# FFN weight hi/lo split moved out of the preamble into the first cross-attention loop, with its own staging buffer, and Pool work reordered

A Trainium2 kernel in raw Bass, reviewed for correctness before it was run.

## The reference

~~~python
import numpy as np
import jax
import jax.numpy as jnp
def _softmax(x, axis=-1):
    return jax.nn.softmax(x, axis=axis)
def _gelu(x):
    return jax.nn.gelu(x, approximate=True)
def _silu(x):
    return jax.nn.silu(x)
def _sigmoid(x):
    return jax.nn.sigmoid(x)
def _layernorm(x, axis=-1, eps=1e-05):
    m = jnp.mean(x, axis=axis, keepdims=True)
    v = jnp.var(x, axis=axis, keepdims=True)
    return (x - m) / jnp.sqrt(v + eps)
def _scatter_add(tgt, idx, src, axis=0):
    return tgt.at[idx].add(src)
def _segment_sum(src, seg, n):
    return jax.ops.segment_sum(src, seg, n)
kernel_name = 'mk_decoder_preln_d1_seqx_r8_1f55f2'
def setup_inputs(seed: int=0):
    np.random.seed(seed)
    _w = jnp.asarray
    def _rec_inputs():
        import jax
        import jax.numpy as jnp
        _rk = jax.random.key(seed)
        x = 7.22e-05 + 1 * jax.random.normal(jax.random.fold_in(_rk, 1), (4, 256, 256), jnp.float32)
        _lenS = 256 - jax.random.randint(jax.random.fold_in(_rk, 7), (4,), 0, max(1, 256 // 4) + 1, jnp.int32)
        _lenS2 = 1601 - jax.random.randint(jax.random.fold_in(_rk, 8), (4,), 0, max(1, 1601 // 4) + 1, jnp.int32)
        _ctx_512P = jax.random.normal(jax.random.fold_in(_rk, 11), (4, 16, 64), jnp.float32)
        _ctx_512c = jax.random.dirichlet(jax.random.fold_in(_rk, 511), 0.3 * jnp.ones((16,), jnp.float32), (4, 1601))
        _ctx_512t = jnp.einsum('bsk,bkd->bsd', _ctx_512c, _ctx_512P)
        _ctx_512t = _ctx_512t * jax.lax.rsqrt(jnp.mean(jnp.square(_ctx_512t)) + 1e-12) * 0.953939
        ctx_512 = -0.000514642 + 1.00011 * (_ctx_512t + 0.3 * jax.random.normal(jax.random.fold_in(_rk, 611), (4, 1601, 64), jnp.float32))
        return (x, ctx_512)
    x, ctx_512 = _rec_inputs()
    def _L0_attn_setup():
        import jax, jax.numpy as jnp
        import numpy as np
        H = 32
        KV = 8
        D = 64
        WIN = 64
        BASE = 10000.0
        def _rope_tables(S):
            inv_freq = 1.0 / BASE ** (jnp.arange(0, D, 2, dtype=jnp.float32) / D)
            t = jnp.arange(S, dtype=jnp.float32)
            freqs = t[:, None] * inv_freq[None, :]
            emb = jnp.concatenate([freqs, freqs], axis=-1)
            return (jnp.cos(emb)[:, None, :], jnp.sin(emb)[:, None, :])
        def _rotate_half(u):
            return jnp.concatenate([-u[..., D // 2:], u[..., :D // 2]], axis=-1)
        key = jax.random.key(seed)
        ks = jax.random.split(key, 5)
        B, S, DIM = (2, 256, 256)
        x = jax.random.normal(ks[0], (B, S, DIM), dtype=jnp.float32)
        wq = jax.random.normal(ks[1], (H * D, DIM), dtype=jnp.float32) * 0.02
        wk = jax.random.normal(ks[2], (KV * D, DIM), dtype=jnp.float32) * 0.02
        wv = jax.random.normal(ks[3], (KV * D, DIM), dtype=jnp.float32) * 0.02
        wo = jax.random.normal(ks[4], (DIM, H * D), dtype=jnp.float32) * 0.02
        return {'x': x, 'wq': wq, 'wk': wk, 'wv': wv, 'wo': wo}
    _L0_attn_all = _L0_attn_setup()
    _L0_attn_in = {k: v for k, v in _L0_attn_all.items() if k in ('wq', 'wk', 'wv', 'wo')}
    del _L0_attn_all
    def _L0_xattn_setup():
        import jax, jax.numpy as jnp
        import numpy as np
        B, S, H, NH, L = (2, 256, 256, 16, 64)
        HD = H // NH
        key = jax.random.key(seed)
        k1, k2, k3, k4, k5 = jax.random.split(key, 5)
        scale = 0.02
        return {'q': jax.random.normal(k1, (B, S, H), dtype=jnp.float32), 'latent_kv': jax.random.normal(k2, (B, S, L), dtype=jnp.float32), 'Wq': jax.random.normal(k3, (H, H), dtype=jnp.float32) * scale, 'Wkv_expand': jax.random.normal(k4, (2 * H, L), dtype=jnp.float32) * scale, 'Wout': jax.random.normal(k5, (H, H), dtype=jnp.float32) * scale}
    _L0_xattn_all = _L0_xattn_setup()
    _L0_xattn_in = {k: v for k, v in _L0_xattn_all.items() if k in ('Wq', 'Wkv_expand', 'Wout')}
    del _L0_xattn_all
    def _L0_ffn_setup():
        import jax, jax.numpy as jnp
        import numpy as np
        def _sparsify_2to4(h):
            B, S, I = h.shape
            g = h.reshape(B, S, I // 4, 4)
            a = jnp.abs(g)
            _, idx = jax.lax.top_k(a, 2)
            pos = jnp.arange(4)
            mask = (pos == idx[..., 0:1]) | (pos == idx[..., 1:2])
            return (g * mask.astype(g.dtype)).reshape(B, S, I)
        key = jax.random.key(seed)
        k1, k2, k3, k4 = jax.random.split(key, 4)
        B, S, H, I = (4, 256, 256, 1024)
        x = jax.random.normal(k1, (B, S, H), dtype=jnp.float32)
        w_gate = jax.random.normal(k2, (H, I), dtype=jnp.float32) / np.sqrt(H)
        w_up = jax.random.normal(k3, (H, I), dtype=jnp.float32) / np.sqrt(H)
        w_down = jax.random.normal(k4, (I, H), dtype=jnp.float32) / np.sqrt(I)
        return {'x': x, 'w_gate': w_gate, 'w_up': w_up, 'w_down': w_down}
    _L0_ffn_all = _L0_ffn_setup()
    _L0_ffn_in = {k: v for k, v in _L0_ffn_all.items() if k in ('w_gate', 'w_up', 'w_down')}
    del _L0_ffn_all
    return {'x': x, 'ctx_512': ctx_512, 'L0_attn_wq': _L0_attn_in['wq'], 'L0_attn_wk': _L0_attn_in['wk'], 'L0_attn_wv': _L0_attn_in['wv'], 'L0_attn_wo': _L0_attn_in['wo'], 'L0_xattn_Wq': _L0_xattn_in['Wq'], 'L0_xattn_Wkv_expand': _L0_xattn_in['Wkv_expand'], 'L0_xattn_Wout': _L0_xattn_in['Wout'], 'L0_ffn_w_gate': _L0_ffn_in['w_gate'], 'L0_ffn_w_up': _L0_ffn_in['w_up'], 'L0_ffn_w_down': _L0_ffn_in['w_down']}
def reference(x, ctx_512, L0_attn_wq, L0_attn_wk, L0_attn_wv, L0_attn_wo, L0_xattn_Wq, L0_xattn_Wkv_expand, L0_xattn_Wout, L0_ffn_w_gate, L0_ffn_w_up, L0_ffn_w_down):
    import jax
    import jax.numpy as jnp
    def _L0_attn_ref(x, wq, wk, wv, wo):
        import jax, jax.numpy as jnp
        import numpy as np
        H = 32
        KV = 8
        D = 64
        WIN = 64
        BASE = 10000.0
        def _rope_tables(S):
            inv_freq = 1.0 / BASE ** (jnp.arange(0, D, 2, dtype=jnp.float32) / D)
            t = jnp.arange(S, dtype=jnp.float32)
            freqs = t[:, None] * inv_freq[None, :]
            emb = jnp.concatenate([freqs, freqs], axis=-1)
            return (jnp.cos(emb)[:, None, :], jnp.sin(emb)[:, None, :])
        def _rotate_half(u):
            return jnp.concatenate([-u[..., D // 2:], u[..., :D // 2]], axis=-1)
        B, S, _ = x.shape
        q = (x @ wq.T).reshape(B, S, H, D)
        k = (x @ wk.T).reshape(B, S, KV, D)
        v = (x @ wv.T).reshape(B, S, KV, D)
        cos, sin = _rope_tables(S)
        q = q * cos + _rotate_half(q) * sin
        k = k * cos + _rotate_half(k) * sin
        q = q.transpose(0, 2, 1, 3)
        k = jnp.repeat(k.transpose(0, 2, 1, 3), H // KV, axis=1)
        v = jnp.repeat(v.transpose(0, 2, 1, 3), H // KV, axis=1)
        scale = 1.0 / jnp.sqrt(jnp.float32(D))
        scores = jnp.einsum('bhqd,bhkd->bhqk', q, k) * scale
        i = jnp.arange(S)[:, None]
        j = jnp.arange(S)[None, :]
        window_mask = jnp.abs(i - j) > WIN // 2
        causal_mask = j > i
        masked = window_mask | causal_mask
        scores = jnp.where(masked[None, None], -jnp.inf, scores)
        attn = jax.nn.softmax(scores, axis=-1)
        out = jnp.einsum('bhqk,bhkd->bhqd', attn, v)
        out = out.transpose(0, 2, 1, 3).reshape(B, S, H * D)
        return out @ wo.T
    def _L0_xattn_ref(q, latent_kv, Wq, Wkv_expand, Wout):
        import jax, jax.numpy as jnp
        import numpy as np
        B, S, H, NH, L = (2, 256, 256, 16, 64)
        HD = H // NH
        b, sq, _ = q.shape
        sk = latent_kv.shape[1]
        qp = q @ Wq.T
        kv = latent_kv @ Wkv_expand.T
        k, v = jnp.split(kv, 2, axis=-1)
        qh = qp.reshape(b, sq, NH, HD).transpose(0, 2, 1, 3)
        kh = k.reshape(b, sk, NH, HD).transpose(0, 2, 1, 3)
        vh = v.reshape(b, sk, NH, HD).transpose(0, 2, 1, 3)
        inv_sqrt_d = 1.0 / jnp.sqrt(jnp.float32(HD))
        scores = jnp.einsum('bhqd,bhkd->bhqk', qh, kh) * inv_sqrt_d
        causal = jnp.tril(jnp.ones((sq, sk), dtype=bool))
        scores = jnp.where(causal, scores, jnp.finfo(scores.dtype).min)
        attn = jax.nn.softmax(scores, axis=-1)
        out = jnp.einsum('bhqk,bhkd->bhqd', attn, vh)
        out = out.transpose(0, 2, 1, 3).reshape(b, sq, H)
        return out @ Wout.T
    def _L0_ffn_ref(x, w_gate, w_up, w_down):
        import jax, jax.numpy as jnp
        import numpy as np
        def _sparsify_2to4(h):
            B, S, I = h.shape
            g = h.reshape(B, S, I // 4, 4)
            a = jnp.abs(g)
            _, idx = jax.lax.top_k(a, 2)
            pos = jnp.arange(4)
            mask = (pos == idx[..., 0:1]) | (pos == idx[..., 1:2])
            return (g * mask.astype(g.dtype)).reshape(B, S, I)
        h = jax.nn.silu(jnp.einsum('bsh,hi->bsi', x, w_gate)) * jnp.einsum('bsh,hi->bsi', x, w_up)
        h_sparse = _sparsify_2to4(h)
        return jnp.einsum('bsi,ih->bsh', h_sparse, w_down)
    x = x + _L0_attn_ref(_layernorm(x, axis=-1), L0_attn_wq, L0_attn_wk, L0_attn_wv, L0_attn_wo)
    x = x + _L0_xattn_ref(_layernorm(x, axis=-1), ctx_512, L0_xattn_Wq, L0_xattn_Wkv_expand, L0_xattn_Wout)
    x = x + _L0_ffn_ref(_layernorm(x, axis=-1), L0_ffn_w_gate, L0_ffn_w_up, L0_ffn_w_down)
    return x
_drawn_inputs = setup_inputs
def setup_inputs(seed=0):
    import zlib
    import numpy as np
    out = dict(_drawn_inputs(seed))
    spreads = {}
    factors = {'L0_attn_wq': 4.545, 'L0_attn_wk': 4.394, 'L0_xattn_Wq': 41.962}
    for name, (base, spread) in spreads.items():
        noise = np.random.default_rng([zlib.crc32(name.encode()), seed]).standard_normal(out[name].shape)
        drawn = base * np.exp(spread * noise) if base else spread * noise
        out[name] = jnp.asarray(drawn.astype(out[name].dtype))
    for name, factor in factors.items():
        out[name] = (out[name] * factor).astype(out[name].dtype)
    return out
~~~

## The kernel before

This version failed with a data race:

~~~text
RaceCondition: Single-core race (core 0)
WRITE(prob) without proper synchronization with prior op READ(prob) which is Pool instruction #35, but this WRITE is only synchronized with Pool instructions through #34.
Prior Instruction I-3895 :  PL TensorTensor wait:S[s_whi]>=3 out=[dt.float32r@wgu_lo_set+2048:[[4096, 128], [1, 1024]]] in=[dt.float32@prob_set:[[2048, 128], [1, 1024]], dt.float32@wgu_hi_set+2048:[[4096, 128], [1, 1024]]] op=AluOpType.subtract  update:S[s_wlo]++1
Current Instruction I-2553 : DVE TensorTensor wait:S[s_max]>=1 out=[dt.float32@prob_set:[[2048, 128], [1, 512]]] in=[dt.float32@ps_set:[[4096, 128], [1, 512]], dt.float32@mx_set:[[32, 128], [1, 8], [0, 64]]] op=AluOpType.subtract  update:S[s_sub]++1
~~~

Parts that the change does not touch are left out, as marked.

~~~python
from contextlib import ExitStack
import numpy as np
import concourse.bass as bass
from concourse import mybir
ALU = mybir.AluOpType
ACT = mybir.ActivationFunctionType
AX = mybir.AxisListType
F32 = mybir.dt.float32
F32R = mybir.dt.float32r
BF16 = mybir.dt.bfloat16
P = 128
B, S, D = 4, 256, 256
KT = D // P
TT = S // P
H, KV, HD = 32, 8, 64
R = H // KV
HALF = HD // 2
WIN = 32
QB = 32
NQB = S // QB
WK = QB + WIN
PAIRS = KV // 2
GROUPS = KV // 4
QG = GROUPS * R
RG = QG + GROUPS
XH, XD, L = 16, 16, 64
HG = XH * XD // P
HPT = P // XD
XU0, XU1 = 4, 8
XU = XU0 + XU1
WCHUNKS = 4
UNITS = NQB + XU
FF = 1024
FC = FF // (4 * P)
EPS = 1e-5
MASKED = -1.0e37
LAG_T, LAG_V = 3, 4
ND = 4
X_FILL = {1: 2, 13: 3}
BANK_S, BANK_PT, BANK_O, BANK_M = 0, 2, 4, 5
NM = 3
NEXT_USES = ["ln1", "k0", "k1", "v0", "v1"] + [f"q{g}" for g in range(QG)] + ["xk", "xv"]
USES = (["ln1", "k0", "wo", "k1", "v0", "v1", "q0", "q1", "ln2", "xq", "q2", "q3", "q4",
         "out", "q5", "q6", "ln3", "gate00", "up00", "gate01", "up01", "q7", "gate10", "up10",
         "gate11", "up11", "down", "xk", "xv"])
LAST_USES = [u for u in USES if u not in NEXT_USES]
def ring_use(name, b):
    if b is None:
        n = NEXT_USES.index(name)
        return n % NM, n // NM
    last = isinstance(b, int) and b == B - 1
    n = (LAST_USES if last else USES).index(name)
    before = len([m for m in range(len(NEXT_USES)) if m % NM == n % NM])
    per = len([m for m in range(len(USES)) if m % NM == n % NM])
    return n % NM, b * per + (before + n // NM)
def pool_sums(n):
    batches, m = divmod(n, RG)
    return batches * (4 * GROUPS + 2 * QG) + (4 * m if m <= GROUPS else 4 * GROUPS + 2 * (m - GROUPS))
def build(nc, x, ctxT, wqk, wv, wo, xwq, xwk, xwv, xwo, wgu, wd, trig, masks, ident, rowmask, out):
    es = ExitStack()
    with es:
        def sb(name, shape, dt=F32):
            return es.enter_context(nc.sbuf_tensor(name, shape, dt))
        def sem(name):
            return es.enter_context(nc.semaphore(name))
        wqk_sb = sb("wqk_sb", [P, KT, RG, 2, P])
        wv_sb = sb("wv_sb", [P, KT, KV * HD])
        wo_sb = sb("wo_sb", [P, PAIRS, R, D])
        xwq_sb = sb("xwq_sb", [P, KT, D])
        xwk_sb = sb("xwk_sb", [L, D])
        xwv_sb = sb("xwv_sb", [L, D])
        xwo_sb = sb("xwo_sb", [P, HG, D])
        wgu_hi = sb("wgu_hi", [P, KT, 2, FC * 4, P], F32R)
        wgu_lo = sb("wgu_lo", [P, KT, 2, FC * 4, P], F32R)
        wd_sb = sb("wd_sb", [P, FC * 4, D])
        trig_sb = sb("trig_sb", [P, 2, S])
        mask_sb = sb("mask_sb", [P, 2 * WK + P], BF16)
        mask_f = sb("mask_f", [P, 2 * WK + P])
        ident_sb = sb("ident_sb", [P, P])
        ident_bf = sb("ident_bf", [P, P], BF16)
        rowmask_sb = sb("rowmask_sb", [P, HPT])
        power = sb("power", [P, TT])
        x_ln = sb("x_ln", [P, TT, D])
        x_res = sb("x_res", [P, TT, D])
        stats = sb("stats", [P, 3, TT, 6])
        moments = sb("moments", [P, 3, TT, 2])
        vareps = sb("vareps", [P, 3, TT])
        rstd = sb("rstd", [P, 3, TT])
        xn = sb("xn", [P, TT, D])
        xnT = sb("xnT", [P, 2, KT, S])
        x3_hi = sb("x3_hi", [P, KT, S], F32R)
        x3_lo = sb("x3_lo", [P, KT, S], F32R)
        rope = sb("rope", [P, 2, 2, 2, S])
        qs = sb("qs", [P, PAIRS, S, R])
        qs_rows = qs[:].rearrange("p c s r -> p c (s r)")
        kd = sb("kd", [P, PAIRS, 2, WIN + S])
        v_sb = sb("v_sb", [P, TT, KV * HD])
        vb = sb("vb", [P, NQB, PAIRS, 2 * HD])
        prob = sb("prob", [P, ND, 512])
        mx = sb("mx", [P, ND, 8])
        total = sb("total", [P, ND, 8])
        inv = sb("inv", [P, ND, 8])
        pT = sb("pT", [P, 2, 512])
        ctx_sb = sb("ctx_sb", [L, S])
        k2T = sb("k2T", [P, HG, S])
        k2d = sb("k2d", [P, HG, HPT, S])
        v2z = sb("v2z", [P, TT, XH, 2 * XD])
        q2T = sb("q2T", [P, HG, S])
        o2T = sb("o2T", [P, HG, S])
        work = k2d[:].rearrange("p g h s -> p (g h) s")
        hidden = work[:, 0:4 * FC, :].rearrange("p (c j) s -> p c j s", c=FC)
        mag = work[:, 4 * FC:4 * FC + 4, :]
        beats = work[:, 4 * FC + 4:4 * FC + 7, :].bitcast(BF16).rearrange("p a (b s) -> p (a b) s", b=2)
        part = sb("part", [P, 4, S], BF16)
        wins = sb("wins", [P, 4, S], BF16)
        ps = es.enter_context(nc.psum_tensor("ps", [P, 8, 512], F32))
        s_ident = sem("s_ident")
        s_trig = sem("s_trig")
        s_masks = sem("s_masks")
        s_wk = sem("s_wk")
        s_wq = sem("s_wq")
        s_wv = sem("s_wv")
        s_wrest = [sem(f"s_w{n}") for n in ("wo", "xattn", "d")]
        s_wo, s_xw, s_wd = s_wrest
        s_xln = sem("s_xln")
        s_xres = sem("s_xres")
        s_ctx = sem("s_ctx")
# ... lines 128 to 135 left out
        s_xn = sem("s_xn")
        s_addP = sem("s_addP")
        s_addV = sem("s_addV")
        s_vb = sem("s_vb")
        s_x3hi = sem("s_x3hi")
        s_wraw = [sem(f"s_wraw{k}") for k in range(2)]
        s_whi = sem("s_whi")
        s_wlo = sem("s_wlo")
        s_score = sem("s_score")
        s_max = sem("s_max")
# ... lines 146 to 148 left out
        s_inv = sem("s_inv")
        s_norm = sem("s_norm")
        s_tr = sem("s_tr")
        s_pT = sem("s_pT")
# ... lines 153 to 162 left out
        s_out = sem("s_out")
        def bank(name, b):
            k, _ = ring_use(name, b)
            return ps[:, BANK_M + k, :]
        def half_banks(name, b):
            return bank(name, b).rearrange("p (t n) -> p t n", t=2)
        def wait_filled(eng, name, b):
            k, n = ring_use(name, b)
            eng.wait_ge(s_filled[k], n + 1)
        def wait_drained(eng, name, b):
            k, n = ring_use(name, b)
            eng.wait_ge(s_drained[k], n + 1)
        def before(b):
            return b - 1 if not isinstance(b, int) or b else None
        def filled(name, b):
            return s_filled[ring_use(name, b)[0]]
        def drained(name, b):
            return s_drained[ring_use(name, b)[0]]
        raw = [prob[:, 2 * h:2 * h + 2, :].rearrange("p a n -> p (a n)") for h in range(2)]
        wcols = KT * 2 * FC * 4 * P // WCHUNKS
        flat = lambda w: w.rearrange("p k w c n -> p (k w c n)")
        wgu_c = [flat(wgu)[:, c * wcols:(c + 1) * wcols] for c in range(WCHUNKS)]
        hi_c = [flat(wgu_hi[:])[:, c * wcols:(c + 1) * wcols] for c in range(WCHUNKS)]
        lo_c = [flat(wgu_lo[:])[:, c * wcols:(c + 1) * wcols] for c in range(WCHUNKS)]
        block = es.enter_context(nc.Block())
        @block.sync
        def _(sp):
            def load_x(b):
                return x[b].rearrange("(t p) d -> p t d", p=P)
            sp.dma_start(x_ln[:], load_x(0)).then_inc(s_xln, 16)
            sp.dma_start(ident_sb[:], ident).then_inc(s_ident, 16)
            for g in (QG, QG + 1):
                sp.dma_start(wqk_sb[:, :, g], wqk[:, :, g]).then_inc(s_wk, 16)
            sp.dma_start(trig_sb[:], trig).then_inc(s_trig, 16)
            sp.dma_start(wv_sb[:], wv).then_inc(s_wv, 16)
            for g in range(0, QG, 2):
                sp.dma_start(wqk_sb[:, :, g:g + 2], wqk[:, :, g:g + 2]).then_inc(s_wq, 16)
            sp.dma_start(mask_f[:], masks).then_inc(s_masks, 16)
            sp.dma_start(rowmask_sb[:], rowmask).then_inc(s_masks, 16)
            sp.dma_start(xwk_sb[:], xwk).then_inc(s_xw, 16)
            sp.dma_start(xwv_sb[:], xwv).then_inc(s_xw, 16)
            sp.dma_start(ctx_sb[:], ctxT[0]).then_inc(s_ctx, 16)
            sp.dma_start(x_res[:], load_x(0)).then_inc(s_xres, 16)
            sp.dma_start(wo_sb[:], wo).then_inc(s_wo, 16)
            sp.dma_start(xwq_sb[:], xwq).then_inc(s_xw, 16)
            sp.dma_start(xwo_sb[:], xwo).then_inc(s_xw, 16)
            for c in range(WCHUNKS):
                if c >= 2:
                    sp.wait_ge(s_wlo, c - 1)
                sp.dma_start(raw[c % 2], wgu_c[c]).then_inc(s_wraw[c % 2], 16)
            sp.dma_start(wd_sb[:], wd).then_inc(s_wd, 16)
            for b in range(B):
                if b + 1 < B:
                    sp.wait_ge(s_xn, 3 * b - 1 if b else 1)
                    sp.dma_start(x_ln[:], load_x(b + 1)).then_inc(s_xln, 16)
                    wait_filled(sp, "xv", before(b))
                    sp.dma_start(ctx_sb[:], ctxT[b + 1]).then_inc(s_ctx, 16)
                wait_drained(sp, "down", b)
                sp.dma_start(out[b].rearrange("(t p) d -> p t d", p=P), x_res[:]).then_inc(s_out, 16)
                if b + 1 < B:
                    sp.wait_ge(s_out, 16 * (b + 1))
                    sp.dma_start(x_res[:], load_x(b + 1)).then_inc(s_xres, 16)
            sp.wait_ge(s_out, 16 * B)
        @block.tensor
        def _(pe):
            def claim(name, b):
                k, n = ring_use(name, b)
                if not (isinstance(n, int) and n == 0):
                    pe.wait_ge(s_drained[k], n)
            def transpose_norm(name, b, n):
                claim(name, b)
                pe.wait_ge(s_xn, n)
                o = half_banks(name, b)
                for k in range(KT):
                    for t in range(TT):
                        mm = pe.transpose(o[:, k, t * P:(t + 1) * P], xn[:, t, k * P:(k + 1) * P],
                                          ident_sb[:])
                mm.then_inc(filled(name, b), 1)
            def rope_group(name, b, g):
                claim(name, b)
                o = half_banks(name, b)
                for half in range(2):
                    for k in range(KT):
                        mm = pe.matmul(o[:, half, :], wqk_sb[:, k, g, half, :], xnT[:, 0, k, :],
                                       start=(k == 0), stop=(k == KT - 1))
                mm.then_inc(filled(name, b), 1)
            def v_tile(name, b, t):
                claim(name, b)
                for k in range(KT):
                    mm = pe.matmul(bank(name, b), xnT[:, 0, k, t * P:(t + 1) * P], wv_sb[:, k, :],
                                   start=(k == 0), stop=(k == KT - 1))
                mm.then_inc(filled(name, b), 1)
            def unit_scores(b, i):
                u = UNITS * b + i
                if not (isinstance(b, int) and u < 2):
                    if i < 2:
                        pe.wait_ge(s_exp, u - 1)
# ... lines 260 to 264 left out
                if i < NQB:
                    if i == 0:
                        pe.wait_ge(s_addP, pool_sums(RG) * (b + 1))
                        pe.wait_ge(s_addV, RG * (b + 1))
                    at = 0 if i == 0 else WK
                    pe.matmul(o, ident_bf[:], mask_sb[:, at:at + WK].unsqueeze(1).broadcast_to([P, KV, WK]),
# ... lines 271 to 275 left out
                else:
                    j = i - NQB
                    if j == 0:
                        wait_drained(pe, "xq", b)
                        pe.wait_ge(s_k2a, b + 1)
                    if j == XU0 // HG:
                        pe.wait_ge(s_k2v, b + 1)
                    tile = 0 if j < XU0 else 1
                    n = 4 if tile == 0 else 2
                    h0 = j * 4 if tile == 0 else (j - XU0) * 2
                    pe.matmul(o.rearrange("p (g k) -> p g k", g=n)[:, :, tile * P:(tile + 1) * P], ident_bf[:],
                              mask_sb[:, 2 * WK:].unsqueeze(1).broadcast_to([P, n, P]), start=True, stop=False,
                              skip_group_check=True)
                    mm = pe.matmul(o, q2T[:, h0 // HPT, tile * P:(tile + 1) * P],
                                   k2d[:, h0 // HPT, h0 % HPT:h0 % HPT + n, 0:(tile + 1) * P],
                                   start=False, stop=True, skip_group_check=True)
                mm.then_inc(s_score, 1)
            def unit_transpose(b, i):
                u = UNITS * b + i
                pe.wait_ge(s_norm, u + 1)
                if not (isinstance(b, int) and u < 2):
                    pe.wait_ge(s_pT, u - 1)
                for c in range(4):
                    mm = pe.transpose(ps[:, BANK_PT + i % 2, c * P:(c + 1) * P],
                                      prob[:, i % ND, c * P:(c + 1) * P], ident_sb[:])
                mm.then_inc(s_tr, 1)
            def unit_values(b, i):
                u = UNITS * b + i
                pe.wait_ge(s_pT, u + 1)
                pT_i = pT[:, i % 2, :].rearrange("p (c n) -> p c n", c=4)
                if i < NQB:
                    if i == 0:
                        pe.wait_ge(s_vb, b + 1)
                        if not (isinstance(b, int) and b == 0):
                            pe.wait_ge(s_o2T, b)
                    else:
# ... lines 312 to 315 left out
                else:
# ... lines 317 to 322 left out
                    for pair in range(2 - tile):
                        quad = (h0 + 2 * pair) % HPT // 2
                        o = ps[32 * quad:32 * quad + 32, BANK_O, :].rearrange("p (g s) -> p g s", g=HG)
                        n = 0
                        for h in range(2):
# ... lines 328 to 346 left out
            def latent_kv(b, n):
                pe.wait_ge(s_ctx, 16 * n)
                claim("xk", b)
                for g in range(HG):
                    mm = pe.matmul(half_banks("xk", b)[:, g, :], xwk_sb[:, g * P:(g + 1) * P], ctx_sb[:],
                                   start=True, stop=True)
# ... lines 353 to 358 left out
            def cross_q(b):
                claim("xq", b)
                wait_drained(pe, "ln2", b)
                for g in range(HG):
                    for k in range(KT):
                        mm = pe.matmul(half_banks("xq", b)[:, g, :], xwq_sb[:, k, g * P:(g + 1) * P],
                                       xnT[:, 1, k, :], start=(k == 0), stop=(k == KT - 1))
                mm.then_inc(filled("xq", b), 1)
            def cross_out(b):
                claim("out", b)
                pe.wait_ge(s_o2T, b + 1)
                for t in range(TT):
                    for g in range(HG):
                        mm = pe.matmul(half_banks("out", b)[:, t, :], o2T[:, g, t * P:(t + 1) * P],
                                       xwo_sb[:, g, :], start=(g == 0), stop=(g == HG - 1))
# ... lines 374 to 386 left out
            def down(b, c):
                if c == 0:
                    claim("down", b)
                for j in range(4):
                    pe.wait_ge(s_kept, 4 * (FC * b + c) + j + 1)
                    for t in range(TT):
                        mm = pe.matmul(half_banks("down", b)[:, t, :], hidden[:, c, j, t * P:(t + 1) * P],
# ... lines 394 to 397 left out
            def batch(b, more):
# ... lines 399 to 439 left out
                if isinstance(b, int) and b == 0:
                    pe.wait_ge(s_wlo, WCHUNKS)
                wait_drained(pe, "ln3", b)
                for j in range(2):
# ... lines 444 to 473 left out
        def _(dve):
            def layer_norm(src, which, n, prior=None):
# ... lines 476 to 488 left out
                for t in range(TT):
                    ins = dve.tensor_scalar(xn[:, t, :], src[:, t, :], moments[:, which, t, 0:1],
                                            rstd[:, which, t:t + 1], ALU.subtract, ALU.mult)
                ins.then_inc(s_xn, 1)
            def rope_group(name, b, g, n):
                wait_filled(dve, name, b)
                if n > 2:
                    dve.wait_ge(s_addP, pool_sums(n - 2))
                src = half_banks(name, b)
                ring = (n - 1) % 2
# ... lines 499 to 502 left out
            def rope_sums(name, b, g, n):
# ... lines 504 to 512 left out
                else:
                    G = g - QG
# ... lines 515 to 522 left out
            def unit_max(b, i):
                u = UNITS * b + i
                g = unit_shape(i)["g"]
                src = ps[:, BANK_S + i % 2, :].rearrange("p (g k) -> p g k", g=g)
# ... lines 527 to 531 left out
                dve.wait_ge(s_max, u + 1)
                if not (isinstance(b, int) and u < ND):
                    dve.wait_ge(s_tr, u - ND + 1)
                dve.tensor_tensor(prob[:, i % ND, :].rearrange("p (g k) -> p g k", g=g), src,
                                  mx[:, i % ND, 0:g].unsqueeze(2).broadcast_to([P, g, 512 // g]),
                                  ALU.subtract).then_inc(s_sub, 1)
            def unit_sum(b, i):
                u = UNITS * b + i
                g = unit_shape(i)["g"]
                dve.wait_ge(s_exp, u + 1)
                if i < NQB:
                    dve.tensor_reduce(total[:, i % ND, 0:g],
                                      prob[:, i % ND, :].rearrange("p (g k) -> p g k", g=g),
                                      AX.X, ALU.add).then_inc(s_sum, 1)
                    dve.wait_ge(s_sum, NQB * b + i + 1)
                if not (isinstance(b, int) and u < ND):
                    dve.wait_ge(s_norm, u - ND + 1)
                dve.reciprocal(inv[:, i % ND, 0:g], total[:, i % ND, 0:g]).then_inc(s_inv, 1)
            def v_blocks(b, q):
# ... lines 551 to 572 left out
            def sparsify(b, c):
                n = FC * b + c + 1
                dve.wait_ge(s_mag, n)
                dve.tensor_tensor(beats[:, 0:2, :], mag[:, 0::2, :], mag[:, 1::2, :], ALU.is_ge)
# ... lines 577 to 585 left out
                dve.tensor_tensor(wins[:, 0, :], part[:, 0, :], b01, ALU.add)
                dve.tensor_tensor(wins[:, 1, :], part[:, 1, :], b01, ALU.subtract)
                dve.tensor_tensor(wins[:, 2, :], b23, part[:, 2, :], ALU.subtract)
                dve.tensor_tensor(wins[:, 3, :], part[:, 3, :], b23, ALU.add).then_inc(s_wins, 1)
                dve.wait_ge(s_wins, n)
# ... lines 591 to 594 left out
            def add_out(b):
                wait_filled(dve, "down", b)
                dve.tensor_tensor(x_res[:], half_banks("down", b), x_res[:], ALU.add)\
                   .then_inc(drained("down", b), 1)
            def next_group(name, b, g, k):
                n = RG * (b + 1) + k
                rope_group(name, b, g, n)
                rope_sums(name, b, g, n)
            def batch(b, more):
                first = isinstance(b, int) and b == 0
                for i in range(NQB + LAG_V):
                    if i < NQB:
                        unit_max(b, i)
                    if 1 <= i <= NQB:
                        unit_sum(b, i - 1)
                    if i == 0 and more:
                        dve.wait_ge(s_xln, 16 * (b + 2))
                        layer_norm(x_ln, 0, 3 * b + 2, ("ln1", None) if first else ("ln3", b - 1))
                    if i == 5:
                        cross_keys(b)
                    if i == 9 and more:
                        next_group("k0", b, QG, 1)
                    if i == 10 and more:
                        next_group("k1", b, QG + 1, 2)
                wait_filled(dve, "wo", b)
                dve.wait_ge(s_xres, 16 * (b + 1))
                dve.tensor_tensor(x_res[:], half_banks("wo", b), x_res[:], ALU.add)\
                   .then_inc(drained("wo", b), 1)
                wait_drained(dve, "wo", b)
                layer_norm(x_res, 1, 3 * b + (3 if more else 2), ("ln1", b) if more else ("ln3", b - 1))
                if more:
                    next_group("q0", b, 0, 3)
                    next_group("q1", b, 1, 4)
                for i in range(XU + LAG_V):
                    if i < XU:
                        unit_max(b, NQB + i)
                    if 1 <= i <= XU:
                        unit_sum(b, NQB + i - 1)
                    if i in X_FILL and more:
                        next_group(f"q{X_FILL[i]}", b, X_FILL[i], 3 + X_FILL[i])
                    if 3 <= i < 3 + NQB and more:
                        v_blocks(b, i - 3)
                if more:
                    next_group("q4", b, 4, 7)
                wait_filled(dve, "out", b)
                dve.tensor_tensor(x_res[:], half_banks("out", b), x_res[:], ALU.add)\
                   .then_inc(drained("out", b), 1)
                wait_drained(dve, "out", b)
                layer_norm(x_res, 2, 3 * b + (4 if more else 3), ("ln2", b))
                dve.wait_ge(s_x3hi, b + 1)
                dve.tensor_tensor(x3_lo[:], half_banks("ln3", b), x3_hi[:].bitcast(F32), ALU.subtract)\
                   .then_inc(drained("ln3", b), 1)
                if more:
                    next_group("q5", b, 5, 8)
                    next_group("q6", b, 6, 9)
                for j in range(2):
                    chunk_values(b, 0, j)
                if more:
                    next_group("q7", b, 7, 10)
                sparsify(b, 0)
                for j in range(2):
# ... lines 656 to 678 left out
        def _(pool):
            def inverse_root(which, n):
                pool.wait_ge(s_var, n)
                pool.tensor_tensor(rstd[:, which, :], vareps[:, which, :], power[:], ALU.pow).then_inc(s_rstd, 1)
            def rope_sums(name, b, g, n):
                wait_drained(pool, name, b)
                ring = (n - 1) % 2
                cos, sin = rope[:, ring, 0], rope[:, ring, 1]
                done = pool_sums(n - 1)
                if g < QG:
                    G, r = g // R, g % R
                    for up in range(2):
                        if done + up:
                            pool.wait_ge(s_addP, done + up)
                        rows = slice(64 * up, 64 * up + 64)
                        pool.tensor_tensor(qs[0:64, 2 * G + up, :, r], cos[rows, 0, :], sin[rows, 1, :],
                                           ALU.subtract).then_inc(s_addP, 1)
                else:
                    G = g - QG
                    for i in range(4):
                        if done + i:
                            pool.wait_ge(s_addP, done + i)
                        rows = slice(32 * i, 32 * i + 32)
                        to = 32 * (i % 2)
                        pool.tensor_tensor(kd[to:to + 32, 2 * G + i // 2, i % 2, WIN:], cos[rows, 0, :],
                                           sin[rows, 1, :], ALU.subtract).then_inc(s_addP, 1)
            def unit_norm(b, i):
                u = UNITS * b + i
                g = 8 if i < NQB else (4 if i - NQB < XU0 else 2)
                pool.wait_ge(s_inv, u + 1)
                p = prob[:, i % ND, :].rearrange("p (g k) -> p g k", g=g)
                pool.tensor_tensor(p, p, inv[:, i % ND, 0:g].unsqueeze(2).broadcast_to([P, g, 512 // g]),
                                   ALU.mult).then_inc(s_norm, 1)
            def next_group(name, b, g, k):
                rope_sums(name, b, g, RG * (b + 1) + k)
            def after_sums(b, k):
                pool.wait_ge(s_addP, pool_sums(RG) * (b + 1) + pool_sums(k))
            def batch(b, more):
                after_sums(b, 0)
                for i in range(NQB):
                    if i == 1 and more:
                        inverse_root(0, 3 * b + 2)
                    unit_norm(b, i)
                if more:
                    pool.wait_ge(s_norm, UNITS * b + NQB)
                    next_group("k0", b, QG, 1)
                    next_group("k1", b, QG + 1, 2)
                    after_sums(b, 2)
                inverse_root(1, 3 * b + (3 if more else 2))
                if more:
                    pool.wait_ge(s_rstd, 3 * b + 3)
                    next_group("q0", b, 0, 3)
                    next_group("q1", b, 1, 4)
                    after_sums(b, 4)
                for i in range(XU + LAG_V):
                    if 1 <= i <= XU:
                        unit_norm(b, NQB + i - 1)
                    if i in X_FILL and more:
                        pool.wait_ge(s_norm, UNITS * b + NQB + min(i, XU))
                        g = X_FILL[i]
                        next_group(f"q{g}", b, g, 3 + g)
                        after_sums(b, 3 + g)
                inverse_root(2, 3 * b + (4 if more else 3))
                if more:
                    pool.wait_ge(s_rstd, 3 * b + 4)
                    for g in range(5, QG):
                        next_group(f"q{g}", b, g, 3 + g)
            pool.wait_ge(s_zero, 1)
            inverse_root(0, 1)
            pool.memset(kd[:], 0.0)
            pool.memset(vb[:], 0.0).then_inc(s_zero, 1)
            pool.wait_ge(s_zero, 3)
            for g in range(GROUPS):
                rope_sums(f"k{g}", None, QG + g, g + 1)
            for g in range(QG):
                rope_sums(f"q{g}", None, g, GROUPS + g + 1)
            pool.wait_ge(s_addP, pool_sums(RG))
            for c in range(WCHUNKS):
                pool.wait_ge(s_whi, c + 1)
                pool.tensor_tensor(lo_c[c], raw[c % 2], hi_c[c].bitcast(F32), ALU.subtract).then_inc(s_wlo, 1)
            for b in range(B):
                batch(b, b + 1 < B)
        @block.scalar
        def _(act):
            def copy_norm(name, b, which):
                wait_filled(act, name, b)
                act.activation(xnT[:, which], half_banks(name, b), ACT.Copy)\
                   .then_inc(drained(name, b), 1)
            def v_copy(name, b, t):
                wait_filled(act, name, b)
                act.activation(v_sb[:, t, :], bank(name, b), ACT.Copy).then_inc(drained(name, b), 1)
            def unit_exp(b, i):
                u = UNITS * b + i
                if i < NQB:
                    act.wait_ge(s_sub, NQB * b + i + 1)
                    act.activation(prob[:, i % ND, :], prob[:, i % ND, :], ACT.Exp, scale=HD ** -0.5)\
                       .then_inc(s_exp, 1)
                    return
# ... lines 777 to 780 left out
                for h in range(g):
                    ins = act.activation(prob[:, i % ND, h * k:(h + 1) * k],
                                         ps[:, BANK_S + i % 2, h * k:(h + 1) * k], ACT.Exp,
                                         bias=mx[:, i % ND, h:h + 1], accum_out=total[:, i % ND, h:h + 1])
                ins.then_inc(s_exp, 1)
            def unit_pT(b, i):
                u = UNITS * b + i
                act.wait_ge(s_tr, u + 1)
                if not (isinstance(b, int) and u < 2):
                    act.wait_ge(s_av, u - 1)
                act.activation(pT[:, i % 2, :], ps[:, BANK_PT + i % 2, :], ACT.Copy).then_inc(s_pT, 1)
            def unit_out(b, i):
                act.wait_ge(s_av, UNITS * b + i + 1)
                act.activation(qs_rows[:, :, i * P:(i + 1) * P],
                               ps[:, BANK_O, :].rearrange("p (c n) -> p c n", c=PAIRS), ACT.Copy).then_inc(s_oT, 1)
            def latent_kv(b):
                wait_filled(act, "xk", b)
                act.activation(k2T[:], half_banks("xk", b), ACT.Copy).then_inc(drained("xk", b), 1)
                wait_filled(act, "xv", b)
                src = half_banks("xv", b).rearrange("p t (h e d) -> p t h e d", h=XH // 2, e=2)
                for e in range(2):
                    for t in range(TT):
                        ins = act.activation(v2z[:, t, e::2, e * XD:(e + 1) * XD], src[:, t, :, e, :], ACT.Copy)
                ins.then_inc(drained("xv", b), 1)
            def cross_keys(b, h):
                if h == 0:
                    wait_drained(act, "xk", before(b))
                ins = act.activation(k2d[:, 0, h, :], k2T[:, 0, :], ACT.Copy, scale=rowmask_sb[:, h:h + 1])
                if h == HPT - 1:
                    ins.then_inc(s_k2a, 1)
# ... lines 811 to 815 left out
            def magnitudes(b, c):
                wait_drained(act, f"up{c}1", b)
                if c:
                    act.wait_ge(s_beats, FC * b + c)
                act.activation(mag, hidden[:, c], ACT.Abs).then_inc(s_mag, 1)
            def batch(b, more):
                for i in range(NQB + LAG_V):
# ... lines 823 to 826 left out
                    if i < NQB:
                        unit_exp(b, i)
                    if i == 2 and more:
                        copy_norm("ln1", b, 0)
                    if 3 <= i < 3 + HPT:
                        cross_keys(b, i - 3)
                if more:
                    v_copy("v0", b, 0)
                    v_copy("v1", b, 1)
                copy_norm("ln2", b, 1)
                wait_filled(act, "xq", b)
                act.activation(q2T[:], half_banks("xq", b), ACT.Copy, scale=XD ** -0.5)\
                   .then_inc(drained("xq", b), 1)
                for i in range(XU + LAG_T):
                    if i >= LAG_T:
                        unit_pT(b, NQB + i - LAG_T)
                    if i < XU:
                        unit_exp(b, NQB + i)
                act.wait_ge(s_av, UNITS * (b + 1))
                act.activation(o2T[:], ps[:, BANK_O, :].rearrange("p (g s) -> p g s", g=HG), ACT.Copy)\
                   .then_inc(s_o2T, 1)
                wait_filled(act, "ln3", b)
                act.activation(x3_hi[:], half_banks("ln3", b), ACT.Copy).then_inc(s_x3hi, 1)
                for j in range(2):
                    gate(b, 0, j)
                magnitudes(b, 0)
                for j in range(2):
                    gate(b, 1, j)
                magnitudes(b, 1)
                if more:
                    latent_kv(b)
                    wait_filled(act, "down", b)
            copy_norm("ln1", None, 0)
            v_copy("v0", None, 0)
            v_copy("v1", None, 1)
            for c in range(WCHUNKS):
                act.wait_ge(s_wraw[c % 2], 16 * (c // 2 + 1))
                act.activation(hi_c[c], raw[c % 2], ACT.Copy).then_inc(s_whi, 1)
            act.wait_ge(s_zero, 3)
            latent_kv(None)
            act.wait_ge(s_masks, 32)
            for b in range(B):
                batch(b, b + 1 < B)
def constants():
    inv_freq = (1.0 / np.float32(10000.0) ** (np.arange(0, HD, 2, dtype=np.float32) / np.float32(HD)))
    angle = np.arange(S, dtype=np.float32)[:, None] * inv_freq.astype(np.float32)[None, :]
    cos, sin = np.cos(angle).T, np.sin(angle).T
    trig = np.tile(np.stack([cos, sin], axis=1), (4, 1, 1)).astype(np.float32)
    q, k = np.arange(QB)[:, None], np.arange(WK)[None, :]
    hidden = (k > WIN + q) | (k < q)
    first = hidden | (k < WIN)
    later = np.arange(P)[None, :] > np.arange(P)[:, None]
    masks = np.concatenate([np.repeat(first, R, 0), np.repeat(hidden, R, 0), later], axis=1)
    masks = np.where(masks, MASKED, 0.0).astype(np.float32)
    rowmask = (np.arange(P)[:, None] // XD == np.arange(HPT)[None, :]).astype(np.float32)
    return trig, masks, np.eye(P, dtype=np.float32), rowmask
def kernel(x, ctx_512, L0_attn_wq, L0_attn_wk, L0_attn_wv, L0_attn_wo, L0_xattn_Wq, L0_xattn_Wkv_expand,
# ... lines 884 to 888 left out
    k = a(L0_attn_wk).reshape(GROUPS, 4, 2, HALF, D).transpose(4, 0, 2, 1, 3).reshape(D, GROUPS, 2, P)
    by_k = lambda w: w.reshape(KT, P, *w.shape[1:]).swapaxes(0, 1)
    ffn = lambda w: by_k(a(w).reshape(D, FC, P, 4).transpose(0, 1, 3, 2).reshape(D, FC * 4, P))
    trig, masks, ident, rowmask = constants()
    arrays = {
# ... lines 894 to 902 left out
        "wgu": np.stack([ffn(L0_ffn_w_gate), ffn(L0_ffn_w_up)], axis=2),
        "wd": a(L0_ffn_w_down).reshape(FC, P, 4, D).transpose(1, 0, 2, 3).reshape(P, FC * 4, D),
        "trig": trig, "masks": masks, "ident": ident, "rowmask": rowmask,
    }
    nc = bacc.Bacc("TRN2", target_bir_lowering=False, num_devices=1)
    args, feeds = {}, {}
    for name, v in arrays.items():
        feeds[f"in_{name}"] = np.ascontiguousarray(v)
        args[name] = nc.dram_tensor(f"in_{name}", v.shape, F32, kind="ExternalInput").ap()
    args["out"] = nc.dram_tensor("out_0", (B, S, D), F32, kind="ExternalOutput").ap()
# ... lines 913 to 916 left out
~~~

## The change

The gate/up weights are split into float32r high and low parts. They now stage through a dedicated two-slot `raw` buffer instead of borrowing `prob`, and the buffer's space is partly paid for by letting `o2T` share `q2T`. The split runs during batch 0's cross-attention loop: ScalarE makes the high part, VectorE subtracts to get the low part, and the last two chunk loads follow the first two subtractions. Pool drops the subtraction, computes the next batch's first `rstd` ahead of unit 0's normalisation, and takes its share of the `q4` rope sums before the third layer norm.

~~~diff
--- before.py
+++ after.py
@@ -28,8 +28,9 @@
 HPT = P // XD
 XU0, XU1 = 4, 8
 XU = XU0 + XU1
 WCHUNKS = 4
+SPLIT_AT = {3: 0, 4: 1, 8: 2, 9: 3}
 UNITS = NQB + XU
 FF = 1024
 FC = FF // (4 * P)
 EPS = 1e-5
@@ -79,8 +80,10 @@
         ident_sb = sb("ident_sb", [P, P])
         ident_bf = sb("ident_bf", [P, P], BF16)
         rowmask_sb = sb("rowmask_sb", [P, HPT])
         power = sb("power", [P, TT])
+        wcols = KT * 2 * FC * 4 * P // WCHUNKS
+        raw = sb("raw", [P, 2, wcols])
         x_ln = sb("x_ln", [P, TT, D])
         x_res = sb("x_res", [P, TT, D])
         stats = sb("stats", [P, 3, TT, 6])
         moments = sb("moments", [P, 3, TT, 2])
@@ -105,9 +108,9 @@
         k2T = sb("k2T", [P, HG, S])
         k2d = sb("k2d", [P, HG, HPT, S])
         v2z = sb("v2z", [P, TT, XH, 2 * XD])
         q2T = sb("q2T", [P, HG, S])
-        o2T = sb("o2T", [P, HG, S])
+        o2T = q2T
         work = k2d[:].rearrange("p g h s -> p (g h) s")
         hidden = work[:, 0:4 * FC, :].rearrange("p (c j) s -> p c j s", c=FC)
         mag = work[:, 4 * FC:4 * FC + 4, :]
         beats = work[:, 4 * FC + 4:4 * FC + 7, :].bitcast(BF16).rearrange("p a (b s) -> p (a b) s", b=2)
@@ -177,10 +180,8 @@
         def filled(name, b):
             return s_filled[ring_use(name, b)[0]]
         def drained(name, b):
             return s_drained[ring_use(name, b)[0]]
-        raw = [prob[:, 2 * h:2 * h + 2, :].rearrange("p a n -> p (a n)") for h in range(2)]
-        wcols = KT * 2 * FC * 4 * P // WCHUNKS
         flat = lambda w: w.rearrange("p k w c n -> p (k w c n)")
         wgu_c = [flat(wgu)[:, c * wcols:(c + 1) * wcols] for c in range(WCHUNKS)]
         hi_c = [flat(wgu_hi[:])[:, c * wcols:(c + 1) * wcols] for c in range(WCHUNKS)]
         lo_c = [flat(wgu_lo[:])[:, c * wcols:(c + 1) * wcols] for c in range(WCHUNKS)]
@@ -205,19 +206,21 @@
             sp.dma_start(x_res[:], load_x(0)).then_inc(s_xres, 16)
             sp.dma_start(wo_sb[:], wo).then_inc(s_wo, 16)
             sp.dma_start(xwq_sb[:], xwq).then_inc(s_xw, 16)
             sp.dma_start(xwo_sb[:], xwo).then_inc(s_xw, 16)
-            for c in range(WCHUNKS):
-                if c >= 2:
-                    sp.wait_ge(s_wlo, c - 1)
-                sp.dma_start(raw[c % 2], wgu_c[c]).then_inc(s_wraw[c % 2], 16)
+            for c in range(2):
+                sp.dma_start(raw[:, c, :], wgu_c[c]).then_inc(s_wraw[c], 16)
             sp.dma_start(wd_sb[:], wd).then_inc(s_wd, 16)
             for b in range(B):
                 if b + 1 < B:
                     sp.wait_ge(s_xn, 3 * b - 1 if b else 1)
                     sp.dma_start(x_ln[:], load_x(b + 1)).then_inc(s_xln, 16)
                     wait_filled(sp, "xv", before(b))
                     sp.dma_start(ctx_sb[:], ctxT[b + 1]).then_inc(s_ctx, 16)
+                if b == 0:
+                    for c in range(2, WCHUNKS):
+                        sp.wait_ge(s_wlo, c - 1)
+                        sp.dma_start(raw[:, c % 2, :], wgu_c[c]).then_inc(s_wraw[c % 2], 16)
                 wait_drained(sp, "down", b)
                 sp.dma_start(out[b].rearrange("(t p) d -> p t d", p=P), x_res[:]).then_inc(s_out, 16)
                 if b + 1 < B:
                     sp.wait_ge(s_out, 16 * (b + 1))
@@ -633,8 +636,13 @@
                     if i in X_FILL and more:
                         next_group(f"q{X_FILL[i]}", b, X_FILL[i], 3 + X_FILL[i])
                     if 3 <= i < 3 + NQB and more:
                         v_blocks(b, i - 3)
+                    if i in SPLIT_AT and first:
+                        c = SPLIT_AT[i]
+                        dve.wait_ge(s_whi, c + 1)
+                        dve.tensor_tensor(lo_c[c], raw[:, c % 2, :], hi_c[c].bitcast(F32), ALU.subtract)\
+                           .then_inc(s_wlo, 1)
                 if more:
                     next_group("q4", b, 4, 7)
                 wait_filled(dve, "out", b)
                 dve.tensor_tensor(x_res[:], half_banks("out", b), x_res[:], ALU.add)\
@@ -715,9 +723,9 @@
                 pool.wait_ge(s_addP, pool_sums(RG) * (b + 1) + pool_sums(k))
             def batch(b, more):
                 after_sums(b, 0)
                 for i in range(NQB):
-                    if i == 1 and more:
+                    if i == 0 and more:
                         inverse_root(0, 3 * b + 2)
                     unit_norm(b, i)
                 if more:
                     pool.wait_ge(s_norm, UNITS * b + NQB)
@@ -737,8 +745,12 @@
                         pool.wait_ge(s_norm, UNITS * b + NQB + min(i, XU))
                         g = X_FILL[i]
                         next_group(f"q{g}", b, g, 3 + g)
                         after_sums(b, 3 + g)
+                if more:
+                    pool.wait_ge(s_norm, UNITS * (b + 1))
+                    next_group("q4", b, 4, 7)
+                    after_sums(b, 7)
                 inverse_root(2, 3 * b + (4 if more else 3))
                 if more:
                     pool.wait_ge(s_rstd, 3 * b + 4)
                     for g in range(5, QG):
@@ -751,12 +763,8 @@
             for g in range(GROUPS):
                 rope_sums(f"k{g}", None, QG + g, g + 1)
             for g in range(QG):
                 rope_sums(f"q{g}", None, g, GROUPS + g + 1)
-            pool.wait_ge(s_addP, pool_sums(RG))
-            for c in range(WCHUNKS):
-                pool.wait_ge(s_whi, c + 1)
-                pool.tensor_tensor(lo_c[c], raw[c % 2], hi_c[c].bitcast(F32), ALU.subtract).then_inc(s_wlo, 1)
             for b in range(B):
                 batch(b, b + 1 < B)
         @block.scalar
         def _(act):
@@ -841,8 +849,12 @@
                     if i >= LAG_T:
                         unit_pT(b, NQB + i - LAG_T)
                     if i < XU:
                         unit_exp(b, NQB + i)
+                    if i in SPLIT_AT and isinstance(b, int) and b == 0:
+                        c = SPLIT_AT[i]
+                        act.wait_ge(s_wraw[c % 2], 16 * (c // 2 + 1))
+                        act.activation(hi_c[c], raw[:, c % 2, :], ACT.Copy).then_inc(s_whi, 1)
                 act.wait_ge(s_av, UNITS * (b + 1))
                 act.activation(o2T[:], ps[:, BANK_O, :].rearrange("p (g s) -> p g s", g=HG), ACT.Copy)\
                    .then_inc(s_o2T, 1)
                 wait_filled(act, "ln3", b)
@@ -858,11 +870,8 @@
                     wait_filled(act, "down", b)
             copy_norm("ln1", None, 0)
             v_copy("v0", None, 0)
             v_copy("v1", None, 1)
-            for c in range(WCHUNKS):
-                act.wait_ge(s_wraw[c % 2], 16 * (c // 2 + 1))
-                act.activation(hi_c[c], raw[c % 2], ACT.Copy).then_inc(s_whi, 1)
             act.wait_ge(s_zero, 3)
             latent_kv(None)
             act.wait_ge(s_masks, 32)
             for b in range(B):
~~~

## The check

The check is the build for the chip, then a run in the instruction-level simulator with its race detector on. The run must end, and the outputs must be finite and agree with the reference within bounds. The ways it can end:

A. it passes
B. a data race: two accesses to the same memory (SBUF, PSUM or DRAM) that nothing orders, a PSUM bank conflict among them
C. a semaphore race: a wait that different increments can meet, or an increment or clear that is not ordered with a wait and can change what the wait sees
D. deadlock or hang: instructions wait on each other for ever, whether the build finds the cycle, the simulator stops, or the run times out
E. NaN or inf turns up in an output or on the way
F. wrong values: finite, but they differ from the reference by more than the check allows
G. a read of memory that was never written or still holds another tile's data, or an access out of bounds
H. the build refuses the kernel: no space, an operand or instruction that the hardware rules do not allow, or a check of the builder such as low-precision accumulation
I. the chip stops the program with an error

## The review, before the run

**Reported race.** `raw` is now its own tensor and no view of `prob` is left. Unit 0's subtraction into `prob` therefore has no Pool reader to race with.

**`raw` slots.**
- `wcols` = 4096/4 = 1024. Chunks 0 and 1 load without waits.
- ACT waits `s_wraw[c % 2]` at 16, 16, 32, 32. DVE waits `s_whi` at 1 to 4.
- SP reloads slot 0 after `s_wlo` ≥ 1 and slot 1 after ≥ 2. Each `s_wlo` follows the matching `s_whi`, so both readers have finished. The two DMAs on one semaphore are never in flight together.
- PE waits `s_wlo` ≥ 4 before the gates, and that covers `wgu_hi` transitively. DVE is now the only incrementer.

**Cycles through the split.**
- In iteration i, DVE issues `unit_max(b, NQB + i)` and `unit_sum` before it waits on `s_whi`. ACT's `unit_exp(b, NQB + i)` therefore has its input.
- ACT's `unit_pT` at i = 3 needs the norm of cross unit 0, whose `s_inv` came from DVE at i = 1.
- At i = 8 ACT needs chunk 2, released by DVE at i = 3. Chunk 3 at i = 9 is released at i = 4.
- SP's earlier waits (`s_xn` ≥ 1 and the preamble `xv`) are already met. All other loads needed in batch 0 are issued before SP blocks.

**`o2T = q2T`.**
- ACT overwrites only after `act.wait_ge(s_av, UNITS * (b + 1))`. That places it after every cross score on PE.
- The next `q2T` write waits for `xq` of b+1, which PE fills after `cross_out(b)` in program order.
- Write-after-write on ACT is ordered through PE both ways.

**Pool `inverse_root(0, …)` at i == 0.** DVE runs the layer norm at its own i == 0, before `unit_sum` of unit 0. With the old placement, Pool waited on `s_inv` for unit 0 while DVE waited on `s_rstd`, which was a cycle. Now `rstd` comes first. The counts stay 3b+2, 3b+3 and 3b+4.

**Pool `q4`.**
- The old Pool program had q2, q3 and q5 to q7 but no q4, so `s_addP` fell short.
- Per batch it now adds 8 + 16 = 24 = `pool_sums(RG)`. `after_sums(b, 7)` expects 8 + 10 = 18, which is right.
- DVE drains q4 before layer norm 2, and Pool sums q4 before `inverse_root(2)`. The orders agree.
- The `s_norm` and `after_sums` fences around the partition-shifting ops are kept.
- The removed preamble wait on `pool_sums(RG)` is repeated by `after_sums(0, 0)`.

**Ring banks.** The slot predecessors are xq→q4→q6, q2→out and q3→q5. Each predecessor is drained before its successor is claimed, without needing later work. The last batch skips q4 on both DVE and Pool.

**Space.** Summing the tensors with 32-byte padding gives about 205,800 bytes per partition before and 211,940 after. The Trainium skill's SBUF page leaves about 208 KiB (212,992) after the descriptor scratch. It fits with roughly 1 KiB to spare; without the alias it would not.

**Operands.** Both inputs of the new subtraction start at partition 0, so the skill's VectorE hazard of inputs in different quadrants does not arise. No new PSUM access or uninitialised read appears, and the arithmetic is unchanged.

**Least trusted place.** The previous run stopped at unit 0, so nothing past that point was exercised. PE's `batch` order is largely left out. A misplaced `ln1`, `k0` or `q4` fill there could still hang, and an unseen wait could still be short. The visible consumers are consistent with the ring order.

Chances: A 0.68, B 0.09, C 0.02, D 0.10, E 0.01, F 0.05, G 0.01, H 0.03, I 0.01.

Forecast: A

## The result

The version passed the check.

## Why

**Staging buffer.** The earlier failure decides this point. Its prior instruction reads `prob` and writes `wgu_lo_set+2048` under `s_whi>=3`. With `wcols` = 1024, that is chunk 2 on Pool. The current one is a DVE subtraction into `prob` in the eight-group shape of a windowed unit. For u < `ND`, `unit_max` skips its `s_tr` wait, and it never waited on `s_wlo`. The new `raw = sb("raw", [P, 2, wcols])` removes the shared bytes, so no wait is needed there.

**Reuse of `raw`.** ACT reads a slot, then `dve.wait_ge(s_whi, c + 1)` lets DVE read it. SP reloads it after `sp.wait_ge(s_wlo, c - 1)`, at 1 for chunk 2 and 2 for chunk 3. DVE is the only incrementer of `s_wlo` and takes chunks 0 to 3 in order. Each reload therefore follows both readers, and PE's wait on `WCHUNKS` means all four splits.

**Place of the reloads.** In SP's order the two reloads now stand after `x_ln` of batch 1. In DVE's order `dve.wait_ge(s_xln, 16 * (b + 2))` at batch 0's first trip (value 32) stands before the split in the later cross loop. Had the reloads stayed in the preamble, SP would wait for `s_wlo` ≥ 1 before loading that `x_ln`. DVE would wait for the load before reaching the split: a deadlock. Not run.

**`o2T = q2T`.** PE reads `q2T` in the cross scores. `act.wait_ge(s_av, UNITS * (b + 1))` stands before the overwrite, and those counts come after the scores on PE. The next `q2T` write waits for `xq` of the next batch, which PE fills after `cross_out`. Overwriting before the last cross score has run could destroy queries that are still to be read. The alias also pays for space: about 211,940 bytes per partition with it, against about 213,980 without and roughly 212,992 usable.

**`inverse_root(0, …)` at i == 0.** In DVE's order the layer norm of trip 0 stands before `unit_sum` of unit 0 in trip 1. In Pool's old order `unit_norm` of unit 0 stood before `inverse_root`. Pool would wait for `s_inv` and DVE for the `rstd` that it reads. The move breaks that. The old order was not run past the race.

**Pool's `q4`.** `pool_sums(RG)` is 4·2 + 2·8 = 24. In batch 0, k0, k1 and q0 to q3 bring `s_addP` to 24 + 8 + 8 = 40. For q5, n = 18, and after the drain of q5 Pool waits for `pool_sums(17)` = 24 + 8 + 10 = 42. Without `q4`, Pool, the only incrementer, would stay at 40 and wait on itself for ever. The added `next_group("q4", b, 4, 7)` supplies the two. Leaving it out was not run.

**What stays open.** The pass covers all the changes together. No run separates them, so the old cycles over `rstd` and `q4` are read from code. Most of PE's `batch` order and the waits inside `layer_norm` are not printed. The numeric margin is not reported either.

## On a chip

The pass says nothing of time: by the SBUF page of the Trainium skill, a VectorE instruction with two SBUF inputs, as the moved subtraction has, contends with a GpSimd instruction that reads SBUF, so it can delay Pool's normalisation or be delayed by it. Whether the chip rounds the `F32R` high part as the simulator does rests on nothing shown.

## The review in hindsight

The forecast was right. The step that decided it was tracing each engine's program order, not only each buffer. "The old Pool program had q2, q3 and q5 to q7 but no q4, so `s_addP` fell short" shows that the change mends more than the reported race, and the count 8 + 16 = 24 closes it. The remark that all other loads needed in batch 0 are issued before SP blocks closes the place where the moved DMA waits could have hung the kernel.

Two statements are slightly firmer than their support. "which was a cycle" leans on a wait for `s_rstd` inside `layer_norm`, in lines that are not printed; the `tensor_scalar` that reads `rstd` makes it likely. The remark on `s_addP` gives no waiter for the shortfall: it is Pool itself, at q5, needing 42 with 40 reached.

## What to carry to other kernels

When work moves from a preamble into a loop, move its DMA waits too, and check what else the issuing queue must load before the loop reaches that work. When two engines each run a share of a list, count the increments that each gives per batch against the closed formula the waits use; one missing entry can leave an engine waiting on itself. A detector stops at the first race, so read the rest of the old program for faults it never reached. When a borrowed buffer becomes its own, add up the bytes per partition again.
